# A change to a kernel

A Trainium2 kernel in raw Bass. Each change is traced through the code before it is run; then its result is given, and at the end why.

## The inputs

From the reference program:

~~~python
kernel_name = 'mk_recurrent_d1_jaxref_r2_0768df'
_drawn_inputs = setup_inputs
def setup_inputs(seed: int=0):
    np.random.seed(seed)
    _w = jnp.asarray
    def _L0_attn_setup():
        import jax, jax.numpy as jnp
        import numpy as np
        B, T, D, R = (8, 1024, 1024, 4)
        key = jax.random.key(seed)
        ks = jax.random.split(key, 9)
        u = jax.random.normal(ks[0], (B, T, D), dtype=jnp.float32)
        a = 3.0 + 0.2 * jax.random.uniform(ks[1], (D,), dtype=jnp.float32)
        b = 0.02 * jax.random.normal(ks[2], (D,), dtype=jnp.float32)
        c = 0.02 * jax.random.normal(ks[3], (D,), dtype=jnp.float32)
        d = 0.02 * jax.random.normal(ks[4], (D,), dtype=jnp.float32)
        gate_w = jax.random.normal(ks[5], (D, D), dtype=jnp.float32) / np.float32(np.sqrt(D))
        gate_b = jnp.zeros((D,), dtype=jnp.float32)
        d_lr_u = 0.02 * jax.random.normal(ks[6], (D, R), dtype=jnp.float32)
        d_lr_v = 0.02 * jax.random.normal(ks[7], (R, D), dtype=jnp.float32)
        return {'u': u, 'a': a, 'b': b, 'c': c, 'd': d, 'gate_w': gate_w, 'gate_b': gate_b, 'd_lr_u': d_lr_u, 'd_lr_v': d_lr_v}
    _L0_attn_in = _L0_attn_setup()
    def _L0_ffn_setup():
        import jax, jax.numpy as jnp
        import numpy as np
        TOP_K = 2
        key = jax.random.key(seed)
        ks = jax.random.split(key, 5)
        B, S, D, INTER, E = (4, 1024, 1024, 1024, 8)
        x = jax.random.normal(ks[0], (B, S, D), dtype=jnp.float32)
        w1 = jax.random.normal(ks[1], (INTER, D), dtype=jnp.float32) * (1.0 / np.sqrt(D))
        w3 = jax.random.normal(ks[2], (INTER, INTER), dtype=jnp.float32) * (1.0 / np.sqrt(INTER))
        w2 = jax.random.normal(ks[3], (D, INTER), dtype=jnp.float32) * (1.0 / np.sqrt(INTER))
        wr = jax.random.normal(ks[4], (E, D), dtype=jnp.float32) * (1.0 / np.sqrt(D))
        return {'x': x, 'w1': w1, 'w3': w3, 'w2': w2, 'wr': wr}
    _L0_ffn_in = _L0_ffn_setup()
    _d = {'L0_attn_u': _L0_attn_in['u'], 'L0_attn_a': _L0_attn_in['a'], 'L0_attn_b': _L0_attn_in['b'], 'L0_attn_c': _L0_attn_in['c'], 'L0_attn_d': _L0_attn_in['d'], 'L0_attn_gate_w': _L0_attn_in['gate_w'], 'L0_attn_gate_b': _L0_attn_in['gate_b'], 'L0_attn_d_lr_u': _L0_attn_in['d_lr_u'], 'L0_attn_d_lr_v': _L0_attn_in['d_lr_v'], 'L0_ffn_w1': _L0_ffn_in['w1'], 'L0_ffn_w3': _L0_ffn_in['w3'], 'L0_ffn_w2': _L0_ffn_in['w2'], 'L0_ffn_wr': _L0_ffn_in['wr']}
    _x0 = _d['L0_attn_u']
    _d['L0_attn_u'] = jax.random.normal(jax.random.fold_in(jax.random.key(seed), 1), (4, 1024, 1024), dtype=_x0.dtype)
    del _x0
    return _d
def setup_inputs(seed=0):
    import zlib
    import numpy as np
    out = dict(_drawn_inputs(seed))
    spreads = {'L0_attn_gate_b': (0.0, 0.8)}
    factors = {'L0_attn_a': 8.0,
     'L0_attn_b': 8.0,
     'L0_attn_c': 8.0,
     'L0_attn_gate_w': 4.385,
     'L0_attn_d_lr_u': 8.0,
     'L0_attn_d_lr_v': 8.0,
     'L0_ffn_w1': 7.842,
     'L0_ffn_w3': 2.955,
     'L0_ffn_wr': 8.0}
    for name, (base, spread) in spreads.items():
        noise = np.random.default_rng([zlib.crc32(name.encode()), seed]).standard_normal(out[name].shape)
        drawn = base * np.exp(spread * noise) if base else spread * noise
        out[name] = jnp.asarray(drawn.astype(out[name].dtype))
    for name, factor in factors.items():
        out[name] = (out[name] * factor).astype(out[name].dtype)
    return out
~~~

## The kernel

This version passes the check below. Parts that the changes do not touch are left out, as marked.

~~~python
from contextlib import ExitStack
import concourse.bass as bass
from concourse import mybir
P = 128
D = 1024
KT = D // P
TOK = 4096
SEQ = 1024
UT = 1024
HT = 512
E = 8
RANK = 4
EPS = 1e-5
Q = 32
NQ = P // Q
QC = D // NQ
BN_ROWS = (11,)
NU = 4
GATE = 4
L2 = 5
NN = L2 + NU
PLACES = 9
BANKS = 5
# ... lines 24 to 26 left out
ALU = mybir.AluOpType
ACT = mybir.ActivationFunctionType
AX = mybir.AxisListType
CA, CB, CC, CD, CG, CU, CV, CW, CN = 0, 8, 16, 24, 32, 40, 72, 104, 360
CHAINS = ((0, 1), (2,), (3, 4), (5, 6))
CHAINS0 = ((0, 1), (3,), (2,), (4,), (5, 6))
OUT_OF = {1: (0, 0), 4: (1, 0), 5: (1, 1), 6: (0, 1)}
AT_OF = {v: k for k, v in OUT_OF.items()}
BLK = {"a": (0, 0), "c": (1, 0), "b": (0, 1), "d": (1, 1)}
LO_PLACE = ("l0", "l1", "f", "b", "c", "a", "d")
X_FROM = ("a", "c", "f", "b", "c", "a", "d")
class Waiter:
    def __init__(self, eng):
        self.eng = eng
        self.seen = {}
    def __call__(self, sem, value):
        if value > self.seen.get(id(sem), 0):
            self.seen[id(sem)] = value
            self.eng.wait_ge(sem, value)
def lo_place(n, i):
    if 1 < n < GATE and i in (2, 5):
        return x_from(n, i)
    return f"l{i}" if n == 0 and i in (2, 3) else LO_PLACE[i]
def x_from(n, i):
    if 1 < n < GATE and i in (2, 5):
        return {2: "a", 5: "f"}[i]
    return X_FROM[i]
def chains(n):
    return CHAINS if n else CHAINS0
def order(n):
    return [i for c in chains(n) for i in c]
def rank(n, i):
    return 7 * n + order(n).index(i)
def layer_of(n):
    return 0 if n < GATE else 1 if n == GATE else 2
def plan():
    extra = {}
    def at(n, i, j, *step):
        g = 7 * n + i
        extra.setdefault((g // 7, g % 7, j), []).append(step)
    for n in range(NN):
        ln = 0 < n < GATE
        if n == 0:
            for step in (("TR", 4), ("TE", 4, 0), ("TE", 4, 1), ("TR", 5), ("TE", 5, 0), ("TE", 5, 1), ("TD", 0), ("HQ", 0),
                         ("S", 0, 3), ("WH", 0, 3), ("TD", 1), ("HQ", 1), ("LZ", 0), ("NB", 7), ("LZ", 1)):
                at(0, 1, 0, *step)
            for step in (("TR", 6), ("TE", 6, 0), ("TE", 6, 1), ("TD", 2), ("HQ", 2), ("WO", 0, 3)):
                at(0, 1, 1, *step)
            for step in (("TR", 7), ("TE", 7, 0), ("TE", 7, 1), ("LZ", 2), ("TD", 3), ("HQ", 3), ("LZ", 3)):
                at(0, 1, 2, *step)
            at(0, 1, 3, "T", 0, 2)
# ... lines 78 to 104 left out
        else:
            late = n > L2
            at(n, -3 if late else -4, 0, "XL", n, "a")
            at(n, -2 if late else -3, 0, "XL", n, "c")
# ... lines 109 to 114 left out
            at(n, *((-1, 3) if first else (0, 1) if late else (-1, 1)), "LO", n, 1)
            if ln:
                at(n, *((-2, 3) if first else (-4, 3)), "LN", n, "a")
                at(n, *((-1, 0) if first else (-3, 2)), "LN", n, "c")
                at(n, *((0, 0) if first else (-1, 3)), "LN", n, "b")
                at(n, 0, 2, "LN", n, "d")
                c = 2 * n
                if first:
                    for i, j, b in ((0, 1, "a"), (0, 1, "c"), (1, 1, "b"), (1, 1, "d")):
                        at(n, i, j, "LQ", n, b)
                    at(n, 2, 0, "RT", c)
                    at(n, 4, 0, "RT", c + 1)
                else:
                    for b in "acbd":
                        at(n, 0, 3, "LQ", n, b)
                    at(n, 1, 3, "RT", c)
                    at(n, 3, 0, "RT", c + 1)
            at(n, 0, 1, "T", n, 1)
            at(n, 0, 3, "T", n, 2)
            at(n, 0, 3, "T", n, 4)
            at(n, 1, 0, "HI", n, 2)
            if n in (GATE, L2):
                at(n, 1, 0, "T", n, 3)
            at(n, 1, 1, "LO", n, 2)
            if n not in (GATE, L2):
                at(n, 1, 1, "T", n, 3)
            for p in (3, 4, 5, 6):
                t = 2 * p + (2 if n >= L2 else 0)
                at(n, t // 4, t % 4, "HI", n, p)
                at(n, t // 4, t % 4 + 1, "LO", n, p)
        if 0 < n < GATE:
            if n == 1:
                when = [(0, i, j) for i, j in ((2, 1), (2, 3), (3, 0), (3, 1), (3, 3), (4, 0), (4, 2), (5, 0))]
            else:
                when = [(n - 1, i, j) for i, j in ((-1, 0), (-1, 2), (0, 1), (0, 3), (1, 2), (2, 2), (3, 2), (4, 1))]
            for t, (m, i, j) in enumerate(when):
                r = n * 8 + t
                at(m, i, j, "STAT", r)
                if r < 8 * GATE - 2:
                    at(m, i, j, "ROW", r + 2)
                if t % 4 == 3:
                    k = 4 * i + j
                    c, v = (1, 4 if r == 11 else 5) if r in (11, 15) else (2, 5)
                    at(m, *divmod(k + c, 4), "MVC", 2 * n + t // 4)
                    at(m, *divmod(k + v - 1, 4), "MV", 2 * n + t // 4)
                    at(m, *divmod(k + v, 4), "BC", 2 * n + t // 4)
        if n in (GATE, L2):
            w = layer_of(n)
            at(n, -6, 0, "WL", w, 0, "11")
            at(n, -5, 0, "WL", w, 1, "12")
            at(n, -4, 0, "WL", w, 2, "11")
            at(n, -3, 0, "WL", w, 3, "21")
            at(n, -2, 0, "WL", w, 4, "22")
            at(n, -5, 1, "WH", w, 0)
            at(n, -3, 3, "WO", w, 0)
            at(n, -4, 1, "WH", w, 1)
            at(n, -2, 1, "WO", w, 1)
            at(n, -1, 0, "S", w, 1)
            at(n, -1, 1, "S", w, 3)
            at(n, -1, 2, "S", w, 2)
            at(n, 0, 0, "WL", w, 6, "12")
            at(n, 0, 3, "WH", w, 2)
            at(n, 1, 0, "S", w, 4)
            at(n, 1, 0, "WO", w, 2)
            at(n, 1, 1, "WH", w, 3)
            at(n, 1, 2, "WO", w, 3)
            at(n, 2, 0, "WH", w, 4)
            at(n, 2, 1, "WO", w, 4)
            at(n, 3, 0, "WH", w, 5)
            at(n, 3, 1, "WO", w, 5)
            at(n, 4, 0, "WH", w, 6)
            at(n, 4, 2, "WO", w, 6)
        if n >= GATE:
            for r in range(8):
                s = 8 * (n - GATE) + r
                if s < 32:
                    at(n, r * 6 // 8, r % 2 * 2, "CP", s)
    at(GATE, 0, 0, "PZ", 0)
    at(GATE, 0, 1, "RM", 0)
    at(GATE, 1, 0, "RD", 0)
    at(GATE, 2, 1, "RB", 0)
    for j in range(4):
        at(GATE, 0, j, "GL", GATE, 1, j)
    for k in range(3):
        at(L2, 1 + 2 * k, 2, f"AT{k}", 0)
    at(NN - 1, 3, 0, "X8", 0)
    at(NN - 1, 3, 1, "W2", 0)
    at(NN - 1, 3, 2, "Y8", 0)
    at(NN - 1, 6, 2, "FT", 0)
    at(NN - 1, 6, 3, "PJ", 0)
    at(NN - 1, 6, 3, "FM", 0)
    steps = [("WARM", 0), ("ROW", 0), ("ROW", 1), ("W0", 0), ("W0", 1), ("ROW", 2), ("W0", 2), ("W0", 3), ("ROW", 3), ("WL", 0, 6, "12"),
             ("ROW", 4), ("ROW", 5), ("ROW", 6), ("ROW", 7), ("WL", 0, 5, "21"), ("WL", 0, 4, "22"), ("CST", 0),
             ("NA", 0), ("NA", 1), ("NB", 0), ("TR", 0), ("NB", 1), ("TR", 1), ("WARM", 1),
             ("WH0", 0), ("WH0", 1), ("TE", 0, 0), ("WO0", 0), ("TE", 1, 0), ("WO0", 1), ("TL", 0, 0), ("TL", 1, 0), ("MP", 0, 0), ("MP", 0, 1),
             ("NA", 2), ("WH0", 2), ("WO0", 2), ("MP", 0, 2), ("NA", 3), ("WH0", 3), ("TE", 0, 1), ("TE", 1, 1),
             ("NB", 2), ("TR", 2), ("WO0", 3), ("NB", 3), ("TR", 3), ("MP", 0, 3), ("WH", 0, 1),
             ("TE", 2, 0), ("TL", 2, 0), ("TE", 3, 0), ("TL", 3, 0), ("TE", 2, 1), ("TE", 3, 1), ("NS", 4),
             ("MP", 1, 0), ("MP", 1, 1), ("MP", 1, 2), ("MP", 1, 3), ("XS", "a"), ("XS", "c"),
             ("TL", 0, 1), ("TL", 1, 1), ("TL", 2, 1), ("TL", 3, 1), ("WO", 0, 1), ("NA", 5), ("NB", 4), ("NA", 6),
             ("PO", 0, 0, 0), ("PO", 0, 0, 1), ("PO", 0, 0, 2), ("PO", 0, 0, 3), ("NB", 5), ("NS", 7), ("NB", 6), ("ROW", 8), ("ROW", 9)]
    gate_tiles = [(i, j) for i in OUT_OF for j in range(4)]
    tiles = [(n, i, j) for n in range(NN) for i in order(n) for j in range(4)]
    def behind(k):
        if k < 0:
            return
        n, i, j = tiles[k]
        if n or i:
            steps.append(("PO", n, i, j))
        if n == 0 and i == 2 and j == 3:
            for t in range(4):
                steps.append(("PU", t))
    def out_of(k):
        if k < 0:
            return
        n, i, j = tiles[k]
        if i in OUT_OF:
            if n < GATE:
                steps.append(("ST", n, i, j))
            elif n == GATE:
                steps.append(("GX", n, i, j))
                m = gate_tiles.index((i, j)) + 4
                if m < 16:
                    steps.append(("GL", n, *gate_tiles[m]))
    for k, (n, i, j) in enumerate(tiles):
        if n or i:
            steps.append(("MM", n, i, j))
        behind(k - 1)
        out_of(k - 2)
        p = rank(n, i) % 7
        if j == 1:
            before = (n, i - 1) if i else (n - 1, 6)
            if before[0] >= L2 and before[1] in OUT_OF:
                if before[1] == 6:
                    steps.extend(("PH", before[0], q) for q in (1, 4, 5, 6))
                elif before[0] == NN - 1 and before[1] > 1:
                    steps.extend(("PH", before[0], q) for q in ((1, 4) if before[1] == 4 else (5,)))
        steps.extend(extra.pop((n, p, j), []))
    assert not extra, list(extra)
    behind(len(tiles) - 1)
    steps.append(("PH", NN - 1, 6))
    steps.append(("FT", 1))
    steps.append(("FM", 1))
    steps.append(("FM", 2))
    steps.append(("FE", 0))
    return steps
def places_of(steps):
    free = [(q, None) for q in range(PLACES)]
    place, after = {}, {}
    def take(n, *names):
        for name in names:
            if (n, name) not in place:
                q, g = free.pop(0)
                place[(n, name)] = q
                after[(n, name)] = g
    for s in steps:
        if s[0] == "TR" and s[1] == 0:
            take(0, "a", "c", "h0", "l0", "h1", "l1")
        elif s[0] == "TR" and s[1] == 4:
            take(0, "b", "d")
        elif s[0] == "MM" and s[2:] == (4, 0) and s[1] <= GATE:
            take(s[1], "o")
        elif s[0] == "MM" and s[2:] == (1, 0) and s[1] >= L2:
            take(s[1], "p")
        elif s[0] == "XL":
# ... lines 280 to 292 left out
        elif s[0] in ("ST", "GX") and s[2:] == (4, 3):
            free.append((place[(s[1], "o")], ("o", s[1])))
        elif s[0] == "PH" and s[2] == 1:
            free.append((place[(s[1], "p")], ("p", s[1])))
        elif s == ("MP", 1, 3) or s[0] == "MM" and s[3] == 3:
            n, i = s[1:3] if s[0] == "MM" else (0, 0)
            for name in (f"h{i}", lo_place(n, i)):
                free.append((place[(n, name)], rank(n, i)))
    for i in range(7):
        for name in (f"h{i}", LO_PLACE[i]):
            q = place[(NN - 1, name)]
            if not any(place[t] == q and after[t] == 7 * (NN - 1) + i for t in place):
                return place, after, q, 7 * (NN - 1) + i
    raise ValueError("no place for the last rows")
def program(nc, x, xT, wB, w11, w2T, small, out):
    steps = plan()
    place, after, tq, after_tail = places_of(steps)
    turn = {}
    kinds = {}
    for s in steps:
        kinds.setdefault(s[0], []).append(s[1:])
    for kind, all_of in kinds.items():
        for k, a in enumerate(all_of):
            turn[(kind, *a)] = k + 1
    def nth(kind, *a):
        return turn[(kind, *a)]
    loads = {}
    seen = [0] * PLACES
    for s in steps:
        if s[0] == "XL":
            q = place[s[1:]]
# ... lines 324 to 326 left out
    seen = [0] * 7
    for s in steps:
        if s[0] == "WL":
            seen[s[2]] += 1
            wloads[s[1:3]] = 16 * seen[s[2]]
    bank, before_in_bank = {}, {}
    held = [None] * BANKS
    for n in range(NN):
        for c, chain in enumerate(chains(n)):
            for j in range(4):
# ... lines 337 to 341 left out
    xh_d = nc.dram_tensor("xh_d", (2, 2, P, 4, HT), F32).ap()
    H_d = nc.dram_tensor("H_d", (NU, 2, 2, P, 4, HT), F32).ap()
    mv_d = nc.dram_tensor("mv_d", (2 * NU, 2, HT), F32).ap()
    with ExitStack() as ctx:
        def sb(name, shape, dt=F32):
            return ctx.enter_context(nc.sbuf_tensor(name, shape, dt))
        def ps(name, shape):
            return ctx.enter_context(nc.psum_tensor(name, shape, F32))
        def sem(name):
            return ctx.enter_context(nc.semaphore(name))
        def both(name):
            with nc.sbuf_tensor(name + "f", [P, 4, HT], F32) as f:
                pass
            return f, sb(name + "r", [P, 4, HT], F32R)
        with nc.sbuf_tensor("w2f", [P, KT, D], F32) as w2f:
            pass
        W = [(both(f"wh{p}"), both(f"wl{p}")) for p in range(7)]
        X = []
        for q in range(PLACES):
            if q == tq:
                with nc.sbuf_tensor("tail", [P, 4, HT], F32) as tail:
# ... lines 363 to 371 left out
        L = sb("L", [P, TOK // P, E])
# ... lines 373 to 389 left out
        def w_f(p, part):
            return W[p][part][0][:, :, :]
        def w_r(p, part):
            return W[p][part][1][:, :, :]
        def w_from(w, p):
            return {0: w_f(2, 1), 1: w_f(6, 1), 2: w_f(6, 0)}.get(p, w_f(p, 1)) if w == 0 else w_f(p, 1)
        def piece(buf, c0, m, n):
            return buf[:, c0:c0 + m * n].rearrange("p (m n) -> p m n", n=n)
# ... lines 398 to 411 left out
        o32 = tb[:, 0:KT * Q].rearrange("p (k e) -> p k e", e=Q)
        y8, x8, fin = tb[:, 256:512], tb[:, 512:768], tb[:, 768:1024]
        gate8 = u3[:, 0, 0:QC]
        yt = lg[:, 0:KT * Q].rearrange("p (k e) -> p k e", e=Q)
        main = [ps(f"main{i}", [P, HT]) for i in range(BANKS)]
        lgp = [ps(f"lgp{i}", [P, HT]) for i in range(2)]
        spare = ps("spare", [P, HT])
        acc = [lgp[1], spare]
        s_row = [sem(f"s_row{i}") for i in range(8)]
        s_pl = [sem(f"s_pl{i}") for i in range(PLACES)]
        s_wl = [sem(f"s_wl{i}") for i in range(7)]
        s_cst = sem("s_cst")
        s_id = sem("s_id")
        s_po = sem("s_po")
        s_pz = sem("s_pz")
        s_na = sem("s_na")
        s_ns = sem("s_ns")
        s_rs = [sem(f"s_rs{t}") for t in range(8)]
        s_nb = sem("s_nb")
        s_tr = sem("s_tr")
        s_tel = sem("s_tel")
        s_ter = sem("s_ter")
        s_xs = [sem(f"s_xs{b}") for b in "acbd"]
        s_ln = sem("s_ln")
        s_dv = sem("s_dv")
        s_hi = sem("s_hi")
        s_lo = sem("s_lo")
        s_t = sem("s_t")
        s_w0 = [sem(f"s_w0{k}") for k in range(4)]
        s_wh0 = sem("s_wh0")
        s_wo0 = sem("s_wo0")
        s_wh = sem("s_wh")
        s_wo = sem("s_wo")
        s_s = sem("s_s")
        s_td = sem("s_td")
        s_hq = sem("s_hq")
        s_lz = sem("s_lz")
        s_mm = sem("s_mm")
        s_pa = sem("s_pa")
        s_p3 = sem("s_p3")
        s_pv = sem("s_pv")
        s_sl = sem("s_sl")
        s_su = [sem(f"s_su{j}") for j in range(4)]
# ... lines 455 to 488 left out
        def row_buf(r):
            if r in (4, 5) or r >= 8:
                return rows[:, r % 2, :]
            p = (6, 6, 5, 5, None, None, 4, 4)[r]
            return w_f(p, 0)[:, 2 * (r % 2):2 * (r % 2) + 2, :].rearrange("p a n -> p (a n)")
        def row_loaded(wait, r):
            if r < 8:
                wait(s_row[r], 16)
            else:
                wait(s_row[4 + r % 2], 16 * ((r - 8) // 2 + 2))
        def stats_in(wait, r):
            of = [q for q in range(8, r + 1) if (q in BN_ROWS) == (r in BN_ROWS)]
            wait(s_sb if r in BN_ROWS else s_st2, len(of))
        def sums(t):
            return acs[:, 1, 0, t % 4:t % 4 + 1], acs[:, 1, 1, t % 4:t % 4 + 1]
        def xf(n, name):
            return X[place[(n, name)]][0][:, :, :]
        def xr(n, name):
            return X[place[(n, name)]][1][:, :, :]
        def in_group(v, q):
            return v.rearrange("p (j q i) -> p q j i", q=NQ, i=Q)[:, q, :, :]
        def done(g):
            return 4 * (g + 1)
# ... lines 512 to 528 left out
        def raw_in(wait, n, b):
            if n == 0:
                wait(s_ter, 4 * 2 if b in "ac" else 4 * 2 + 4 * 2)
            elif n < GATE:
                wait(s_ln, nth("LN", n, b))
            else:
                q, v = loads[(n, b)]
                wait(s_pl[q], v)
        def x_in(wait, n, i):
            if n == 0 and i < 2:
                wait(s_tel, max(nth("TL", t, i) for t in range(4)))
            elif n == 0 and i == 3:
                wait(s_lz, 4)
            else:
                wait(s_lo, nth("LO", n, i))
        def s_in(wait, w, k):
            wait(s_s, nth("S", w, k))
        def w_in(wait, w, i):
            if w == 0 and i == 0:
                wait(s_wo0, 4)
            else:
                wait(s_wo, nth("WO", w, i))
        def mm(n, i, j):
            return 4 * rank(n, i) + j + 1
        def pv(n, i, j):
            return 20 * n + 4 * (i - 2) + j + 1
        def pa(n, i, j):
            return 8 * n + 4 * i + j + 1
        def sl(n, i, j):
            return 12 * n + 4 * (i - 4) + j + 1
        def c_buf(n, i, j):
            if i == 1 and n >= L2:
                return xf(n, "p")[:, j, :]
            if i in (1, 5):
                return u3[:, j, :]
            if i == 6:
                return s1[:, j, :]
            return xf(n, "o")[:, j, :] if n < L2 else xt[:, j, :]
        def c_ready(wait, n, i, j):
            if i == 1:
                wait(s_pa, pa(n, i, j))
            else:
                wait(s_sl, sl(n, i, j))
        def c_gone(wait, n, i, j):
            if n < GATE:
                s, v = {1: (s_su[j], 32 * n + 16), 5: (s_su[j], 32 * n + 32), 6: (s_ss[j], 16 * n + 16),
                        4: (s_sg[j], 16 * n + 16)}[i]
                wait(s, v)
            elif n == GATE:
                wait(s_gx, nth("GX", n, i, j))
            else:
                wait(s_ph, nth("PH", n, i))
        def bank_free(wait, n, i, j):
            was = before_in_bank[(n, i, j)]
            if was is None:
                return
            if was[1] < 2:
                wait(s_pa, pa(*was))
            elif was[:2] == (0, 3):
                wait(s_p3, was[2] + 1)
            else:
                wait(s_pv, pv(*was))
        def tr_banks(t):
            return (lgp[1], spare) if t % 2 else (main[4], lgp[0])
        ending = [bank[(NN - 1, 6, j)] for j in range(4)]
        FB = [b for b in range(BANKS) if b not in ending][0]
        fb_user = {}
# ... lines 596 to 599 left out
        def _(eng):
            wait = Waiter(eng)
            ncopy = 0
            for s in steps:
                kind = s[0]
                if kind == "ROW":
# ... lines 606 to 616 left out
                elif kind == "WL":
                    w, p, b = s[1:]
                    if w:
                        g = 7 * ((GATE, L2)[w - 1] - 1) + p
                        wait(s_mm, done(g))
                    eng.dma_start(w_f(p, 1), wB[w, int(b[0]) - 1, int(b[1]) - 1]).then_inc(s_wl[p], 16)
                elif kind == "XL":
# ... lines 624 to 631 left out
                    else:
                        for j in range(4):
                            c_gone(wait, n - L2, AT_OF[(kh, h)], j)
                        src = H_d[n - L2, kh, h]
                    eng.dma_start(xf(n, b), src).then_inc(s_pl[loads[(n, b)][0]], 16)
                elif kind == "XS":
                    b = s[1]
                    raw_in(wait, 0, b)
                    kh, h = BLK[b]
                    eng.dma_start(xh_d[kh, h], xf(0, b)).then_inc(s_xs["acbd".index(b)], 16)
                elif kind == "MV":
                    wait(s_mvs, nth(*s))
# ... lines 644 to 677 left out
                elif kind == "W2":
                    wait(s_mm, done(7 * (NN - 1) + 1))
                    for r in range(2):
                        eng.dma_start(w2f[:, 4 * r:4 * r + 4, :],
# ... lines 682 to 688 left out
        def _(eng):
# ... lines 690 to 699 left out
            def link(ins):
                count[0] += 1
                ins.then_inc(s_po, 1)
                wait(s_po, count[0])
            for s in steps:
                kind = s[0]
                if kind == "NA":
                    t = s[1]
                    wait(s_na, nth(*s))
# ... lines 709 to 744 left out
        def _(eng):
            wait = Waiter(eng)
            count = [0]
            def link(ins):
                count[0] += 1
                ins.then_inc(s_ac, 1)
                wait(s_ac, count[0])
            wait(s_po, 2)
            eng.activation(nm[:, :], mhalf[:, 0:1], ACT.Silu)
            def squares(row, total, square, where):
                link(eng.activation(row, row, ACT.Copy, accum_out=total))
                link(eng.activation(nm[:, :], total, ACT.Copy, scale=-1.0 / D))
                return eng.activation(where, row, ACT.Square, bias=nm[:, 0:1], accum_out=square)
            for s in steps:
                kind = s[0]
                if kind == "TE":
                    t, h = s[1:]
                    wait(s_tr, 2 * nth("TR", t) - 1 + h)
                    bk = tr_banks(t)[h][:, :].rearrange("p (k t) -> p k t", t=P)
                    ts = slice(t % 4 * P, (t % 4 + 1) * P)
                    if t < 4:
                        eng.activation(xr(0, f"h{h}")[:, :, ts], bk, ACT.Copy)
                    b = ("a", "c", "b", "d")[2 * (t // 4) + h]
                    eng.activation(xf(0, b)[:, :, ts], bk, ACT.Copy).then_inc(s_ter, 1)
                elif kind == "WH0":
                    k = s[1]
                    wait(s_w0[k], 16)
                    eng.activation(w_r(0, 0)[:, k, :], w_from(0, 0)[:, k, :], ACT.Copy).then_inc(s_wh0, 1)
                elif kind == "HQ":
                    t = s[1]
                    vacated(wait, 0, "h3")
                    wait(s_td, nth("TD", t))
                    ts = slice(t * P, (t + 1) * P)
                    eng.activation(xr(0, "h3")[:, :, ts], xf(0, "f")[:, :, ts], ACT.Copy).then_inc(s_hq, 1)
                elif kind == "HI":
                    n, i = s[1:]
                    vacated(wait, n, f"h{i}")
                    if i in (0, 1, 6):
                        raw_in(wait, n, x_from(n, i))
                    else:
                        wait(s_t, nth("T", n, {2: 2, 3: 3, 4: 4, 5: 1}[i]))
                    eng.activation(xr(n, f"h{i}"), xf(n, x_from(n, i)), ACT.Copy).then_inc(s_hi, 1)
                elif kind == "WH":
                    w, p = s[1:]
                    src = w_from(w, p)
                    if p in (0, 1, 4):
# ... lines 791 to 796 left out
                    if w == 0 and p >= 4:
                        wait(s_tr, 2 * (8, 4, 2)[p - 4])
                    eng.activation(w_r(p, 0), src, ACT.Copy).then_inc(s_wh, 1)
                elif kind == "PO":
                    n, i, j = s[1:]
                    bk = main[bank[(n, i, j)]][:, :]
                    if i == 0:
                        wait(s_mm, mm(n, i, j))
                        if n:
                            c_gone(wait, n - 1, 6, j)
                        eng.activation(s1[:, j, :], bk, ACT.Copy).then_inc(s_pa, 1)
                    elif (n, i) == (0, 3):
                        wait(s_mm, mm(n, i, j))
                        c_gone(wait, 0, 1, j)
                        eng.activation(u3[:, j, :], bk, ACT.Copy).then_inc(s_p3, 1)
                    elif i in OUT_OF:
                        o = OUT_OF[i][0]
                        if i == 1:
                            wait(s_mm, mm(n, i, j))
                            if n >= L2:
                                vacated(wait, n, "p")
                            elif n:
# ... lines 819 to 821 left out
                        dst = c_buf(n, i, j)
                        src = bk if i == 1 else dst
                        if n == GATE:
                            wait(s_hb, 1)
# ... lines 826 to 839 left out
                elif kind == "STAT":
                    r = s[1]
                    h, t = r // 4 % 2, r % 4
                    if r in BN_ROWS:
                        continue
                    row_loaded(wait, r)
                    if t == 0:
# ... lines 847 to 854 left out
                elif kind == "PZ":
                    wait(s_cst, 16)
                    eng.activation(hb[:, :], cst[:, CG:CG + KT], ACT.Copy, scale=0.5).then_inc(s_hb, 1)
                    eng.activation(aa[:, :], cst[:, CA:CA + KT], ACT.Tanh).then_inc(s_hb, 1)
                elif kind == "FE":
                    wait(s_fm, 1)
                    eng.activation(gate8, main[FB][:, 0:QC], ACT.Silu).then_inc(s_fe, 1)
                    wait(s_fin, 1)
                    for q in range(NQ // 2, NQ):
                        eng.dma_start(out[0:E, q * QC:(q + 1) * QC], fin[rows8[q], :]).then_inc(s_out, 16)
        @block.tensor
        def _(eng):
            wait = Waiter(eng)
            def three(o, sh, sl_, mh, ml, first, last):
                eng.matmul(o, sh, mh, start=first, stop=False, skip_group_check=True)
                eng.matmul(o, sh, ml, start=False, stop=False, skip_group_check=True)
                return eng.matmul(o, sl_, mh, start=False, stop=last, skip_group_check=True)
            for s in steps:
                kind = s[0]
                if kind == "WARM":
                    wait(s_id, 1)
                    idle = main[0] if s[1] else spare
                    for q in range(14 if s[1] else 29):
                        eng.transpose(idle[:, q % 4 * P:(q % 4 + 1) * P], ident[:, :], ident[:, :])
                    wait(s_id, 2)
                elif kind == "TR":
                    t = s[1]
                    wait(s_nb, nth("NB", t))
                    if t >= 2:
                        wait(s_ter, max(nth("TE", t - 2, h) for h in range(2)))
                    for h in range(2):
                        for q in range(4):
                            k = 4 * h + q
                            ins = eng.transpose(tr_banks(t)[h][:, q * P:(q + 1) * P], row_buf(t)[:, k * P:(k + 1) * P],
                                                ident[:, :])
                        ins.then_inc(s_tr, 1)
                elif kind == "MP":
                    half, k = s[1:]
                    wait(s_tel, max(nth("TL", 2 * half + t, 0) for t in range(2)))
                    wait(s_wo0, k + 1)
                    ts = slice(2 * P * half, 2 * P * (half + 1))
                    xh, xl = xr(0, "h0"), xr(0, "l0")
                    wh, wl = w_r(0, 0), w_r(0, 1)
                    for j in range(4):
                        js = slice(j * P, (j + 1) * P)
                        ins = three(main[bank[(0, 0, j)]][:, ts], wh[:, k, js], wl[:, k, js], xh[:, k, ts], xl[:, k, ts],
                                    half == 0 and k == 0, False)
                        if half and k == 3:
                            ins.then_inc(s_mm, 1)
                elif kind == "MM":
                    n, i, j = s[1:]
                    w = layer_of(n)
                    o = main[bank[(n, i, j)]][:, :]
                    bank_free(wait, n, i, j)
                    if n == 0 and i == 3:
                        wait(s_ter, 16)
                    w_in(wait, w, i)
                    x_in(wait, n, i)
                    xh, xl = xr(n, f"h{i}"), xr(n, lo_place(n, i))
                    wh, wl = w_r(i, 0), w_r(i, 1)
                    js = slice(j * P, (j + 1) * P)
                    begins, ends = (i in [c[e] for c in chains(n)] for e in (0, -1))
                    for k in range(4):
                        first, last = begins and k == 0, ends and k == 3
                        if n < L2:
                            ins = three(o, wh[:, k, js], wl[:, k, js], xh[:, k, :], xl[:, k, :], first, last)
                        else:
                            ins = three(o, xh[:, k, js], xl[:, k, js], wh[:, k, :], wl[:, k, :], first, last)
                    ins.then_inc(s_mm, 1)
                elif kind == "LQ":
# ... lines 925 to 929 left out
                    if n == 0:
                        wait(s_ter, 16)
                    elif kh == 0:
                        wait(s_rt, c - 1)
                    for k in range(4):
                        for q in range(NQ):
                            ins = eng.matmul(lgp[h][Q * q:Q * (q + 1), 0:P].rearrange("p (j i) -> p j i", i=Q),
                                             wr32[:, 4 * kh + k, :], in_group(xf(n, b)[:, k, :], q),
                                             start=(kh == 0 and k == 0), stop=(kh == 1 and k == 3))
                    ins.then_inc(s_lq, 1)
                elif kind == "PH" or kind == "PJ":
                    n, i = s[1:] if kind == "PH" else (NN - 1, 6)
                    o, h = OUT_OF[i]
                    last = (n, i) == (NN - 1, 6)
                    wait(s_pz, 2)
                    wait(s_rt, 2 * NU)
                    u = n - L2
                    for j in (range(3) if kind == "PJ" else range(3, 4) if last else range(4)):
                        c_ready(wait, n, i, j)
                        for q in range(NQ):
                            ins = eng.matmul(acc[o][Q * q:Q * (q + 1), 0:P].rearrange("p (k i) -> p k i", i=Q),
                                             Pz[:, 8 * u + 4 * h + j, :], in_group(c_buf(n, i, j), q),
                                             start=(u == 0 and h == 0 and j == 0), stop=(u == NU - 1 and h == 1 and j == 3))
                    if kind == "PH":
                        ins.then_inc(s_ph, 1)
                elif kind == "AT1":
# ... lines 956 to 971 left out
        def _(eng):
            wait = Waiter(eng)
            count = [0]
            def link(ins):
                count[0] += 1
                ins.then_inc(s_dv, 1)
                wait(s_dv, count[0])
            def tt(o, a, b, op):
                return eng.tensor_tensor(o, a, b, op)
# ... lines 981 to 995 left out
                def col(c0):
                    return cst[:, c0:c0 + KT].unsqueeze(2).to_broadcast([P, KT, E])
# ... lines 998 to 1007 left out
            for s in steps:
                kind = s[0]
                if kind == "NA":
                    t = s[1]
                    row_loaded(wait, t)
# ... lines 1013 to 1017 left out
                elif kind == "STAT" and s[1] in BN_ROWS:
                    r = s[1]
                    row_loaded(wait, r)
                    st = bst[:, r // 4 % 2, :]
                    eng.bn_stats(st[:, 0:6], row_buf(r)[:, 0:HT])
                    link(eng.bn_stats(st[:, 6:12], row_buf(r)[:, HT:D]))
                    eng.bn_aggr(mv0[:, r % 8, :], st).then_inc(s_sb, 1)
                elif kind == "MV":
                    k = nth(*s)
                    wait(s_mv, k)
                    wait(s_po, 3)
                    if k > 1:
                        wait(s_mvd, 16 * NQ * (k - 1))
                    eng.transpose(mvs[:, :], mvu[:, s[1] % 2, :]).then_inc(s_mvs, 1)
                elif kind == "NB":
                    t = s[1]
                    wait(s_rs[t], 1)
                    eng.tensor_scalar(row_buf(t), row_buf(t), mv0[:, t, 0:1], mv0[:, t, 1:2],
                                      ALU.subtract, ALU.mult).then_inc(s_nb, 1)
                elif kind == "TL":
                    t, h = s[1:]
                    wait(s_ter, nth("TE", t, h))
                    ts = slice(t * P, (t + 1) * P)
                    tt(xr(0, f"l{h}")[:, :, ts], xf(0, "ac"[h])[:, :, ts],
                       xr(0, f"h{h}")[:, :, ts].bitcast(F32), ALU.subtract).then_inc(s_tel, 1)
                elif kind == "WO0":
                    k = s[1]
                    wait(s_wh0, k + 1)
                    tt(w_r(0, 1)[:, k, :], w_from(0, 0)[:, k, :], w_r(0, 0)[:, k, :].bitcast(F32), ALU.subtract).then_inc(s_wo0, 1)
                elif kind == "TD":
                    t = s[1]
                    wait(s_ter, max(nth("TE", t + 4, h) for h in range(2)))
                    ts = slice(t * P, (t + 1) * P)
                    tt(xf(0, "f")[:, :, ts], xf(0, "d")[:, :, ts], xf(0, "b")[:, :, ts], ALU.subtract).then_inc(s_td, 1)
                elif kind == "LZ":
                    t = s[1]
                    wait(s_hq, nth("HQ", t))
                    vacated(wait, 0, "l3")
                    ts = slice(t * P, (t + 1) * P)
                    tt(xr(0, "l3")[:, :, ts], xf(0, "f")[:, :, ts], xr(0, "h3")[:, :, ts].bitcast(F32),
                       ALU.subtract).then_inc(s_lz, 1)
                elif kind == "LN":
                    n, b = s[1:]
                    kh, h = BLK[b]
                    wait(s_pl[loads[(n, b)][0]], loads[(n, b)][1])
                    wait(s_bc[h], 16 * n)
                    mean, rstd = (bcs[h][:, r, :].unsqueeze(1).to_broadcast([P, 4, HT]) for r in range(2))
                    link(tt(xf(n, b), xf(n, b), mean, ALU.subtract))
                    tt(xf(n, b), xf(n, b), rstd, ALU.mult).then_inc(s_ln, 1)
                elif kind == "LO":
                    n, i = s[1:]
# ... lines 1069 to 1077 left out
                    else:
# ... lines 1079 to 1081 left out
                        if n == 0:
                            wait(s_xs[3], 16)
                    tt(xr(n, lo_place(n, i)), xf(n, x_from(n, i)), xr(n, f"h{i}").bitcast(F32), ALU.subtract).then_inc(s_lo, 1)
                elif kind == "T":
                    n, k = s[1:]
                    a, b, c, d = (xf(n, q) for q in "abcd")
                    aside = 1 < n < GATE
                    if k == 1 and aside:
                        raw_in(wait, n, "a")
                        raw_in(wait, n, "b")
                        vacated(wait, n, "f")
                        ins = tt(xf(n, "f"), b, a, ALU.subtract)
                    elif k == 2 and aside:
                        raw_in(wait, n, "d")
# ... lines 1096 to 1098 left out
                        wait(s_lq, nth("LQ", n, "a"))
                        ins = tt(a, d, xf(n, "f"), ALU.subtract)
                    elif k == 1:
                        raw_in(wait, n, "a")
# ... lines 1103 to 1112 left out
                    elif (n, k) == (0, 2):
                        raw_in(wait, 0, "a")
                        wait(s_hq, 4)
                        wait(s_lz, 4)
                        ins = tt(xf(0, "f"), xf(0, "f"), a, ALU.add)
                    elif k == 2:
                        vacated(wait, n, "f")
                        raw_in(wait, n, "d")
                        wait(s_t, nth("T", n, 1))
                        ins = tt(xf(n, "f"), d, a, ALU.subtract)
                    elif k == 3:
                        raw_in(wait, n, "d")
# ... lines 1125 to 1128 left out
                    else:
# ... lines 1130 to 1136 left out
                        if n < GATE:
                            wait(s_lq, nth("LQ", n, "c"))
                        ins = tt(c, c, a if aside else xf(n, "f"), ALU.subtract)
                    ins.then_inc(s_t, 1)
                elif kind == "S":
                    w, k = s[1:]
                    def lo_of(p):
                        return w_f(p, 1)
                    if k == 1:
# ... lines 1146 to 1149 left out
                        else:
                            for p in (3, 4):
                                wait(s_wl[p], wloads[(w, p)])
                            wait(s_mm, done(7 * ((GATE, L2)[w - 1] - 1) + 5))
                            ins = tt(lo_of(5), lo_of(3), lo_of(4), ALU.add)
                    elif k == 3:
# ... lines 1156 to 1189 left out
                elif kind == "PO":
                    n, i, j = s[1:]
                    if i < 2 or (n, i) == (0, 3):
                        continue
                    bk = main[bank[(n, i, j)]][:, :]
                    wait(s_mm, mm(n, i, j))
                    old = s1[:, j, :]
# ... lines 1197 to 1199 left out
                    elif i == 3:
                        wait(s_pv, pv(n, 2, j))
                        if n < L2:
                            c_gone(wait, n, 1, j)
                        else:
                            c_gone(wait, n - 1, 5, j)
                        dst = u3[:, j, :]
                    elif i == 4:
                        if n < L2:
                            vacated(wait, n, "o")
                        elif n == L2:
                            wait(s_gx, 16)
                        else:
# ... lines 1213 to 1221 left out
                    else:
                        dst = old
                    tt(dst, old, bk, ALU.add).then_inc(s_pv, 1)
                elif kind == "PU":
                    j = s[1]
# ... lines 1227 to 1229 left out
                elif kind == "GX":
# ... lines 1231 to 1236 left out
                    buf = c_buf(n, i, j)
                    first8 = (u3 if i == 1 else xf(n, "o"))[:, :, 0:E]
                    ins = eng.scalar_tensor_tensor(buf, buf, 1.0, xt[:, k % 4, :], ALU.add, ALU.mult,
                                                   accum_out=us[:, h, e:e + 1])
# ... lines 1241 to 1261 left out
                elif kind == "RM":
                    wait(s_rt, 2 * NU)
                    wait(s_ln, nth("LN", GATE - 1, "d"))
                    def each(v):
                        return v.unsqueeze(2).to_broadcast([P, TOK // P, E])
                    number = iota[:, :].unsqueeze(1).to_broadcast([P, TOK // P, E])
                    of = L[:, :, :]
                    for r in range(2):
                        link(eng.tensor_reduce(top[:, r, :], of, AX.X, ALU.max))
                        link(tt(chosen[r], of, each(top[:, r, :]), ALU.is_equal))
                        link(tt(chosen[r], chosen[r], number, ALU.mult))
# ... lines 1273 to 1287 left out
                elif kind == "FT":
                    i = s[1]
                    wait(s_ph, nth("PH", NN - 1, 6 if i else 5))
                    wait(s_oz, 1)
                    k0 = 4 * (1 - i)
# ... lines 1293 to 1299 left out
def kernel(**inputs):
# ... lines 1301 to 1305 left out
    def rows(v):
        return np.ascontiguousarray(v.reshape(KT, P, -1).transpose(1, 0, 2).reshape(P, -1))
    def blocks(w):
        return w.reshape(2, HT, 2, 4, P).transpose(0, 2, 4, 3, 1)
# ... lines 1310 to 1320 left out
    args = [nc.dram_tensor(n, a.shape, mybir.dt.from_np(a.dtype), kind="ExternalInput").ap() for n, a in arrays.items()]
    out = nc.dram_tensor("out", (TOK, D), F32, kind="ExternalOutput").ap()
# ... lines 1323 to 1326 left out
~~~

## The check

Each version is built for the chip and then run in the instruction-level simulator with its race detector on. The run must end, and the outputs must be finite and agree with the reference within bounds. A version can fail by a data race, a semaphore race, a deadlock, NaN or inf, wrong values, a read of memory that it has not written, or a refusal by the build. The simulator fills memory that was never written with NaN and refuses most reads of bytes that still belong to an earlier tile.

## Change 1, to the kernel above

~~~diff
--- before.py
+++ after.py
@@ -174,7 +174,7 @@
             at(n, -1, 2, "S", w, 2)
             at(n, 0, 0, "WL", w, 6, "12")
             at(n, 0, 3, "WH", w, 2)
-            at(n, 1, 0, "S", w, 4)
+            at(n, 1, 3, "S", w, 4)
             at(n, 1, 0, "WO", w, 2)
             at(n, 1, 1, "WH", w, 3)
             at(n, 1, 2, "WO", w, 3)
@@ -205,8 +205,8 @@
     at(NN - 1, 6, 3, "FM", 0)
     steps = [("WARM", 0), ("ROW", 0), ("ROW", 1), ("W0", 0), ("W0", 1), ("ROW", 2), ("W0", 2), ("W0", 3), ("ROW", 3), ("WL", 0, 6, "12"),
              ("ROW", 4), ("ROW", 5), ("ROW", 6), ("ROW", 7), ("WL", 0, 5, "21"), ("WL", 0, 4, "22"), ("CST", 0),
-             ("NA", 0), ("NA", 1), ("NB", 0), ("TR", 0), ("NB", 1), ("TR", 1), ("WARM", 1),
-             ("WH0", 0), ("WH0", 1), ("TE", 0, 0), ("WO0", 0), ("TE", 1, 0), ("WO0", 1), ("TL", 0, 0), ("TL", 1, 0), ("MP", 0, 0), ("MP", 0, 1),
+             ("NA", 0), ("NA", 1), ("NB", 0), ("TR", 0), ("WH0", 0), ("WO0", 0), ("NB", 1), ("TR", 1), ("WARM", 1),
+             ("WH0", 1), ("TE", 0, 0), ("WO0", 1), ("TE", 1, 0), ("TL", 0, 0), ("TL", 1, 0), ("MP", 0, 0), ("MP", 0, 1),
              ("NA", 2), ("WH0", 2), ("WO0", 2), ("MP", 0, 2), ("NA", 3), ("WH0", 3), ("TE", 0, 1), ("TE", 1, 1),
              ("NB", 2), ("TR", 2), ("WO0", 3), ("NB", 3), ("TR", 3), ("MP", 0, 3), ("WH", 0, 1),
              ("TE", 2, 0), ("TL", 2, 0), ("TE", 3, 0), ("TL", 3, 0), ("TE", 2, 1), ("TE", 3, 1), ("NS", 4),
@@ -247,8 +247,8 @@
             if before[0] >= L2 and before[1] in OUT_OF:
                 if before[1] == 6:
                     steps.extend(("PH", before[0], q) for q in (1, 4, 5, 6))
-                elif before[0] == NN - 1 and before[1] > 1:
-                    steps.extend(("PH", before[0], q) for q in ((1, 4) if before[1] == 4 else (5,)))
+                elif before == (NN - 1, 5):
+                    steps.extend(("PH", before[0], q) for q in (1, 4, 5))
         steps.extend(extra.pop((n, p, j), []))
     assert not extra, list(extra)
     behind(len(tiles) - 1)
@@ -430,6 +430,7 @@
         s_nb = sem("s_nb")
         s_tr = sem("s_tr")
         s_tel = sem("s_tel")
+        s_teh = sem("s_teh")
         s_ter = sem("s_ter")
         s_xs = [sem(f"s_xs{b}") for b in "acbd"]
         s_ln = sem("s_ln")
@@ -763,7 +764,9 @@
                     bk = tr_banks(t)[h][:, :].rearrange("p (k t) -> p k t", t=P)
                     ts = slice(t % 4 * P, (t % 4 + 1) * P)
                     if t < 4:
-                        eng.activation(xr(0, f"h{h}")[:, :, ts], bk, ACT.Copy)
+                        ins = eng.activation(xr(0, f"h{h}")[:, :, ts], bk, ACT.Copy)
+                        if (t, h) == (1, 0):
+                            ins.then_inc(s_teh, 1)
                     b = ("a", "c", "b", "d")[2 * (t // 4) + h]
                     eng.activation(xf(0, b)[:, :, ts], bk, ACT.Copy).then_inc(s_ter, 1)
                 elif kind == "WH0":
@@ -874,7 +877,7 @@
                 if kind == "WARM":
                     wait(s_id, 1)
                     idle = main[0] if s[1] else spare
-                    for q in range(14 if s[1] else 29):
+                    for q in range(10 if s[1] else 29):
                         eng.transpose(idle[:, q % 4 * P:(q % 4 + 1) * P], ident[:, :], ident[:, :])
                     wait(s_id, 2)
                 elif kind == "TR":
@@ -882,6 +885,8 @@
                     wait(s_nb, nth("NB", t))
                     if t >= 2:
                         wait(s_ter, max(nth("TE", t - 2, h) for h in range(2)))
+                    if t == 3:
+                        wait(s_tel, nth("TL", 1, 0))
                     for h in range(2):
                         for q in range(4):
                             k = 4 * h + q
@@ -1036,9 +1041,14 @@
                                       ALU.subtract, ALU.mult).then_inc(s_nb, 1)
                 elif kind == "TL":
                     t, h = s[1:]
-                    wait(s_ter, nth("TE", t, h))
                     ts = slice(t * P, (t + 1) * P)
-                    tt(xr(0, f"l{h}")[:, :, ts], xf(0, "ac"[h])[:, :, ts],
+                    of = xf(0, "ac"[h])[:, :, ts]
+                    if (t, h) == (1, 0):
+                        wait(s_teh, 1)
+                        of = tr_banks(t)[h][:, :].rearrange("p (k t) -> p k t", t=P)
+                    else:
+                        wait(s_ter, nth("TE", t, h))
+                    tt(xr(0, f"l{h}")[:, :, ts], of,
                        xr(0, f"h{h}")[:, :, ts].bitcast(F32), ALU.subtract).then_inc(s_tel, 1)
                 elif kind == "WO0":
                     k = s[1]
~~~

### Trace

**Step 1. Hunks in order.**
- `plan`: `("S", w, 4)` moves from slot (1, 0) to (1, 3) for w = 1 and 2. It touches the `lo_of` weight buffers, `s_s` and the turns of kind `S`.
- Prologue: `WH0 0` and `WO0 0` move ahead of `NB 1` and `TR 1`.
- `PH` for n = NN-1 = 8: q = 1, 4 and 5 are now all emitted when `before == (8, 5)`.
- New semaphore `s_teh`, incremented by the hi copy of `TE 1 0`.
- `WARM 1`: 10 transposes instead of 14.
- `TR 3` gains a wait on `s_tel`.
- `TL 1 0` reads PSUM `main[4]` instead of `xf(0, "a")`.

**Step 2. What S 4 must read.**
The printed loads for w ≥ 1 put raw blocks in the low buffers: p0 = "11", p1 = "12", p2 = "11", p3 = "21", p4 = "22", and later p6 = "12". There is no load for p5. The printed k == 1 body is `tt(lo_of(5), lo_of(3), lo_of(4), ALU.add)`, so lo5 = W21 + W22. The bodies of k = 2, 3 and 4 are left out.

The seven-product scheme can be recovered from the activation side. T1 = b - a, T2 = d - T1, T3 from d, T4 = c - T2, and i = 6 takes raw d. That is Winograd's scheme: S1 = W21 + W22, S2 = S1 - W11, S3 = W11 - W21, S4 = W12 - S2. The weight of product 6, multiplied by raw d, is S4. This fits p6 being loaded with "12", and p2 and p3 being formed in their own slots.

**Step 3. Lifetime of those operands, before the change.**
`w_f(p, 1)` and `w_r(p, 1)` come from `both()`, where the f tensor is released before the r tensor is opened, so they are one set of bytes. `WO w p` computes the residual into `w_r(p, 1)`, as its `WO0` form prints: source minus hi, into part 1. For w ≥ 1 the source is `w_from(w, p) = w_f(p, 1)`, the destination bytes themselves. After `WO w 2`, lo2 no longer holds S2. It holds S2 minus its rounded high part.

In the passing order, slot (1, 0) receives `S w 4` and then `WO w 2`, because `at` appends in call order. S 4 therefore reads lo2 while it still holds S2. This closes the passing order.

**Step 4. The same lifetime after the change, GATE (n = 4, w = 1).**
- (4, -1, 2): `S 1 2`, lo2 = S2.
- (4, 0, 0): `WL 1 6`, lo6 = W12.
- (4, 0, 3): `WH 1 2`, hi2 = rounded S2.
- (4, 1, 0): `WO 1 2`, lo2 = residual of S2.
- (4, 1, 1): `WH 1 3`.
- (4, 1, 2): `WO 1 3`, lo3 = residual of S3.
- (4, 1, 3): `S 1 4`.

With lo2 as its operand, S 4 would then give, if DVE gets that far, lo6 ≈ W12 - (tiny residual), which is nearly W12 and lacks -S2. L2 (n = 5, w = 2) has the same sequence.

**Step 5. Could the unseen body use other operands that survive?**
S4 also equals W12 + S3 - W22, but lo3 is overwritten at (1, 2), before (1, 3). It also equals W12 + W11 - S1. The raw W11 in p0 is consumed by `WO w 0` at (-3, 3), and the copy in p2 turned into S2. The high part hi2 survives, but it is only a rounded S2, and a body that added hi2 to lo2 would have been wrong in the passing order, where lo2 was still raw. Each of these forms, taken from the raw low buffers, needs bytes that have gone by (1, 3). The hidden lines do not rescue the move.

**Step 6. Effect downstream.**
`WH w 6` at (4, 0) and `WO w 6` at (4, 2) would then split the wrong lo6. `MM n 6` multiplies it by d for n = 4 in layer 1 and for n = 5 to 8 in layer 2. The gate scales are large and S2 has the size of the weights, so the output error would be of first order. The values stay finite, because all the bytes were written.

Could this be a hang? S order for w = 1 and 2 stays 1, 3, 2, 4, `turn` is rebuilt from the steps, and `WH w 6` still follows S 4. The count is reached unless a left-out wait holds DVE ahead of S 4.

Could the new read after `WO w 2` be reported as a race first? The Trainium skill's VectorE page says a same-engine read-after-write is not safe by itself. DVE waits on its own later completions through `link`, and `AT0` at (5, 1, 2) falls after `WO 2 2` at (5, 1, 0). Its body is left out, so a race report remains possible but unproved.

**Step 7. Prologue order.**
ACT runs `WH0 0` after `wait(s_w0[0], 16)`. It reads `w_f(2, 1)` and writes `w_r(0, 0)`. Row buffers 0 and 1 lie in `w_f(6, 0)`, so nothing overlaps. `WO0 0` waits for `s_wh0` ≥ 1, and the increments keep the order 0, 1, 2, 3. `NB 1` merely queues behind `WO0 0` on DVE, and `WH0 0` does not depend on it. There is no cycle.

**Step 8. TL 1 0 from PSUM.**
`tr_banks(1)[0]` is `main[4]`. The hi copy increments `s_teh` to 1, and DVE then reads `main[4]` and h0, the bank ordered through ACT's wait on `s_tr` and h0 through `s_teh`. One PSUM and one SBUF input are legal, and both are [128, 4, 128].

The next writer of `main[4]` is `TR 3`. It waits for `s_tel` ≥ nth(TL 1 0) = 2, and for TE 1, so overwriting is closed. Later `s_ter` waits keep their values: `TL 2 0` needs 5, and `raw_in` needs 8 for a and c.

One exposure is left. ACT's second copy reads `main[4]` while DVE may read it too. The skill's PSUM page counts concurrent ScalarE and VectorE reads of one bank and quadrant as a collision on silicon. Both are reads, so no data order is violated, and whether the simulator reports it is not shown.

**Step 9. WARM and PH.**
Ten transposes still cover all four column groups of `main[0]`, and `MP 0 0` begins with `start=True`.

For n = 8, PH order stays 1, 4, 5, 6. PH 5 is emitted at (8, 6, 1), before `FT 0` at (8, 6, 2), and accumulation flags depend on u, h and j, so the sequence is the same. Freeing "p" of n = 8 later has no taker after it.

**Step 10. Weighing.**
The S 4 move puts S 4 behind `WO w 2` in layers 1 and 2 on every schedule, likely giving finite wrong outputs. The read-read sharing of `main[4]` and the same-engine read after `WO w 2` could be reported earlier as races, but neither is certain. The forecast is wrong values.

Verdict before the run: it gives wrong values (chance of passing: 5 in 100).

### Result

The version failed with a data race.

~~~text
PsumBankConflict: PSUM bank conflict (core 0): DVE READ(lgp1) and the earlier Activation READ(lgp1) both use PSUM bank 6, partitions 0-31, and nothing orders them: the earlier instruction is Activation instruction #7 and engine DVE is only synchronized with Activation instructions through #6.
Prior Instruction I-500 : ACT Activation out=[dt.float32@x0f_set+128:[[2048, 128], [512, 4], [1, 128]]] in=[dt.float32@lgp1_set:[[512, 128], [1, 512]], 0, 1, 0] func=ActivationFunctionType.Copy  update:S[s_ter]++1
Current Instruction I-5572 : DVE TensorTensor wait:S[s_teh]>=1 out=[dt.float32r@x3r_set+128:[[2048, 128], [512, 4], [1, 128]]] in=[dt.float32@lgp1_set:[[512, 128], [1, 512]], dt.float32@x2r_set+128:[[2048, 128], [512, 4], [1, 128]]] op=AluOpType.subtract  update:S[s_tel]++1
~~~

## Trying a fix

Step 8 found it, naming `main[4]`; `tr_banks(1)[0]` is `lgp[1]`. `s_teh` orders I-5572 after Activation #6, not #7 (I-500). The raw copy must wait for `TL 1 0`, keeping the early read. Steps 3-5 likely also expose `S w 4`: restore its slot.

~~~diff
--- before.py
+++ after.py
@@ -175,5 +175,5 @@
             at(n, 0, 0, "WL", w, 6, "12")
             at(n, 0, 3, "WH", w, 2)
-            at(n, 1, 3, "S", w, 4)
+            at(n, 1, 0, "S", w, 4)
             at(n, 1, 0, "WO", w, 2)
             at(n, 1, 1, "WH", w, 3)
@@ -768,4 +768,5 @@
                         if (t, h) == (1, 0):
                             ins.then_inc(s_teh, 1)
+                            wait(s_tel, nth("TL", 1, 0))
                     b = ("a", "c", "b", "d")[2 * (t // 4) + h]
                     eng.activation(xf(0, b)[:, :, ts], bk, ACT.Copy).then_inc(s_ter, 1)
~~~

The raw copy of `TE 1 0` now starts after `s_tel` reaches 2, so the two reads of `lgp1` are ordered. No cycle appears: `TL 0 0`, `WO0 1` and `TL 1 0` need only earlier Activation work. `S w 4` returns to the passing order, ahead of `WO w 2`. The moved `PH` steps could still meet a left-out wait, but each buffer they read keeps its data, so a pass is likely. Chance of passing: 88 in 100.

The patched version passed the check.

The run confirms that the added wait orders Activation's raw copy behind DVE's read, which cures the conflict. It gives up the overlap of those two reads and the later slot of `S w 4`. That slot was restored on a guess at left-out lines, and no run tested it alone. Another place to mend is to issue the raw copy as a later step, still ordered after `TL 1 0`, so that the wait falls there. The patched version was not run on a chip.

## Why change 1 failed

The deciding rule is in the message and in the Trainium skill's PSUM page: two engines on one bank and quadrant need an order, even read against read.

Before the change, `wait(s_ter, nth("TE", t, h))` protected these lines. Activation raised `s_ter` with its raw copy, the last read of the bank in `TE 1 0`, and DVE then took its operand from `xf(0, "a")` in SBUF. `TL 1 0` did not read the bank at all.

Overlapping reads also matter on real trn2 hardware: the PSUM page measured `PSUM_COLLISION` and wrong read data for a ScalarE read against a VectorE read.

The trace in hindsight. Step 8 found the pair and then set it aside: "Both are reads, so no data order is violated, and whether the simulator reports it is not shown." It had just cited the page that counts this as a collision. The unconditional second copy beside the single `s_teh` increment showed that nothing ordered the two. Step 10 then ranked it as uncertain, though it lies in the prologue, far ahead of `S w 4`.

Steps 1, 8 and 10 also named the wrong bank, `main[4]`. `return (lgp[1], spare) if t % 2 else (main[4], lgp[0])` gives `lgp[1]` for t = 1; `TR 3` is still its next writer there.

Steps 3 to 6 argued that `S w 4` after `WO w 2` gives wrong values. No run tested that: the failing run stopped at the bank conflict, and the patched version has `S w 4` back in slot (1, 0). The operands are in omitted lines, so the fault stays likely and unproved.

To carry over. When a consumer's wait is moved to an earlier instruction of the producing engine, list every later access by that engine to the PSUM bank and quadrant that the consumer uses; a read against a read still needs an order.
